# A change to a kernel

A Trainium2 kernel in raw Bass. Each change is traced through the code before it is run; then its result is given, and at the end why.

## The inputs

From the reference program:

~~~python
kernel_name = 'mk_gnn_resnorm_d2_gnn_r8_3d297f'
~~~

The reference program's inputs, by name, type and shape:

~~~text
x: float32 [6250, 256]
src: int32 [100000]
dst: int32 [100000]
L0_gnn_Wq: float32 [256, 256]
L0_gnn_Wk: float32 [256, 256]
L0_gnn_Wv: float32 [256, 256]
L0_gnn_ln_g: float32 [256]
L0_gnn_ln_b: float32 [256]
L0_gnn_W1: float32 [256, 1024]
L0_gnn_b1: float32 [1024]
L0_gnn_prelu_alpha: float32 [1024]
L0_gnn_W2: float32 [1024, 256]
L0_gnn_b2: float32 [256]
L1_gnn_W: float32 [256, 256]
L1_gnn_b: float32 [256]
~~~

## The kernel

This version passes the check below. Parts that the changes do not touch are left out, as marked.

~~~python
from contextlib import ExitStack
import concourse.bass as bass
from concourse import mybir
ALU = mybir.AluOpType
ACT = mybir.ActivationFunctionType
AX = mybir.AxisListType
F32 = mybir.dt.float32
BF16 = mybir.dt.bfloat16
I32 = mybir.dt.int32
P = 128
N_NODES, F, HEADS = 6250, 256, 8
DH = F // HEADS
# ... lines 13 to 18 left out
WINS = -(-N_NODES // P)
WINS_PAD = WINS + 1
# ... lines 21 to 23 left out
TROWS = 112
TPR = -(-TILES // TROWS)
TILES_PAD = TROWS * TPR
GS = 4
RING = 4
LAP = GS * RING
assert LAP * HEADS == P
SLOTS = -(-(TILES + WINS - 1) // (2 * LAP)) * 2 * LAP
SLOTS_TAB = -(-SLOTS // P) * P
SC = SLOTS_TAB // P
# ... lines 34 to 39 stand in the diff
    if not isinstance(value, int) or value > 0:
        eng.wait_ge(sem, value)
def laps(eng, body, count):
# ... lines 43 to 46 left out
class Shared:
    def __init__(self, nc, life):
        self.nc, self.life = nc, life
    def sb(self, name, shape, dt, life):
        return life.enter_context(self.nc.sbuf_tensor(name, shape, dt))
    def ps(self, name, shape, dt, life):
        return life.enter_context(self.nc.psum_tensor(name, shape, dt))
    def sem(self, name):
        return self.life.enter_context(self.nc.semaphore(name))
def build(nc, x, xT, edges, wqkv, ln_g, ln_b, w1, b1, alpha, w2, b2, wT, bl, out):
    with ExitStack() as top:
# ... lines 58 to 67 left out
        e.neg_loc = e.sb("neg_loc", [P, SLOTS_TAB], F32, top)
        e.win_at = e.sb("win_at", [P, SLOTS_TAB], I32, top)
        e.iota_f = e.sb("iota_f", [P, P], F32, top)
        e.ident_f = e.sb("ident_f", [P, P], F32, top)
# ... lines 72 to 85 stand in the diff
                e.row_ones = e.sb("row_ones", [TROWS, 1], F32, edge_life)
                e.thr = e.sb("thr", [TROWS, WINS + 1], F32, edge_life)
# ... lines 88 to 101 left out
def build_tables(nc, e):
    with ExitStack() as ctx:
# ... lines 104 to 107 left out
        wcol = e.sb("wcol", [WINS, 8], F32, ctx)
        begun = e.sb("begun", [WINS, SLOTS_TAB], F32, ctx)
        ended = e.sb("ended", [WINS, SLOTS_TAB], F32, ctx)
        own = e.sb("own", [WINS, SLOTS_TAB], F32, ctx)
# ... lines 112 to 121 left out
        end_diag = e.sb("end_diag", [P, 2, SC, P], F32, ctx)
        end_key = e.sb("end_key", [P, 2, SLOTS_TAB], F32, ctx)
# ... lines 124 to 129 stand in the diff
        ps_t = e.ps("ps_t", [P, 4, 4, P], F32, ctx)
        ed_out = e.sem("ed_out")
        tab_d = e.sem("tab_d")
        tab_pe = e.sem("tab_pe")
        tab_a = e.sem("tab_a")
# ... lines 135 to 157 left out
        def _(dve):
            done = [0]
            def step(ins):
                done[0] += 1
                ins.then_inc(tab_d, 1)
                dve.wait_ge(tab_d, done[0])
            step(dve.tensor_copy(edge_dst[:], ed[:, :, P::P - 1]))
            step(dve.tensor_tensor(past_last[:], e.thr[:, 0:WINS].unsqueeze(1).to_broadcast([TROWS, TPR, WINS]),
                                   edge_dst[:, :, 1:2].to_broadcast([TROWS, TPR, WINS]), ALU.is_gt))
            step(dve.tensor_tensor(past_first[:], e.thr[:, 1:WINS + 1].unsqueeze(1).to_broadcast([TROWS, TPR, WINS]),
# ... lines 168 to 174 stand in the diff
            step(dve.tensor_tensor(wcol[:, 5:6], wcol[:, 0:1], wcol[:, 3:4], ALU.subtract))
            step(dve.tensor_scalar(begun[:], e.slot_row[:], wcol[:, 3:4], None, ALU.is_ge))
            step(dve.tensor_scalar(ended[:], e.slot_row[:], wcol[:, 4:5], None, ALU.is_ge))
            step(dve.tensor_tensor(own[:], begun[:], ended[:], ALU.subtract))
# ... lines 179 to 188 left out
            step(dve.scalar_tensor_tensor(key[:], got[:, :, P:2 * P], 1.0, in_both[:], ALU.add, ALU.mult))
            step(dve.tensor_tensor(e.cut[:, :, 1:P], key[:, :, 1:P], key[:, :, 0:P - 1], ALU.not_equal))
            step(dve.tensor_scalar(e.cut[:, :, 1:P], e.cut[:, :, 1:P], -BIG, None, ALU.mult))
# ... lines 192 to 202 stand in the diff
            step(dve.tensor_tensor(picked[:].rearrange("p e (l s) -> p e l s", s=LAP),
                                   end_key[:].rearrange("p e (l s) -> p e l s", s=LAP),
                                   e.slot_sel[:].unsqueeze(1).unsqueeze(1).to_broadcast([P, 2, SLOTS_TAB // LAP, LAP]),
# ... lines 206 to 381 left out
                def step(ins):
                    k[0] += 1
                    ins.then_inc(sort_d, 1)
                    dve.wait_ge(sort_d, base + k[0])
# ... lines 386 to 459 left out
QB = 5
QLAPS = WINS_PAD // (2 * QB)
Q_SCALE = float(F) ** -0.5
def project(nc, e):
    assert WINS_PAD % (2 * QB) == 0 and Q_SCALE == 2.0 ** -4
    with ExitStack() as ctx:
        xt = e.sb("xt", [P, 2, FC, QB * P], F32, ctx)
        w_sb = e.sb("w_sb", [P, FC, 3 * F], F32, ctx)
        kv_sb = e.sb("kv_sb", [P, 2, QB, 2 * F], F32, ctx)
        ps_kv = e.ps("ps_kv", [P, 2, 512], F32, ctx)
# ... lines 470 to 475 stand in the diff
        consts = e.sem("consts")
        xt_in = [e.sem("xt_in0"), e.sem("xt_in1")]
        projected = e.sem("projected")
# ... lines 479 to 484 stand in the diff
        @block.sync
        def _(sp):
            def load(i, b):
                wait(sp, projected, (2 * i + b - 1) * QB)
                sp.dma_start(xt[:, b], xT_v[:, :, bass.ds((2 * i + b) * (QB * P), QB * P)]).then_inc(xt_in[b], 16)
            def store(i, b):
                sp.wait_ge(kv_copied, (2 * i + b + 1) * QB)
                sp.dma_start(kv_v[:, bass.ds((2 * i + b) * QB, QB), :], kv_sb[:, b]).then_inc(kv_stored[b], 16)
# ... lines 493 to 507 left out
        def _(pool):
# ... lines 509 to 511 left out
            pool.iota(e.slot_row[:], [[1, SLOTS_TAB]], base=0, channel_multiplier=0,
                      allow_small_or_imprecise_dtypes=True).then_inc(consts, 1)
            pool.iota(e.slot_col[:], [[P, SC]], base=0, channel_multiplier=1,
                      allow_small_or_imprecise_dtypes=True).then_inc(consts, 1)
            pool.memset(e.cut[:], 0.0).then_inc(consts, 1)
            pool.iota(e.iota_f[:], [[1, P]], base=0, channel_multiplier=0,
                      allow_small_or_imprecise_dtypes=True).then_inc(consts, 1)
            pool.memset(e.ident_f[:], 0.0).then_inc(consts, 1)
            pool.memset(e.head_eq[:], 1.0).then_inc(consts, 1)
# ... lines 521 to 527 stand in the diff
                               channel_multiplier=1).then_inc(consts, 1)
            pool.affine_select(e.head_eq[:].rearrange("p (h s) -> p h s", s=LAP),
# ... lines 530 to 541 stand in the diff
                for b in range(2):
                    pe.wait_ge(xt_in[b], 16 * (i + 1))
                    for m in range(QB):
                        done = (2 * i + b) * QB + m
                        par = (b * QB + m) % 2
                        wait(pe, kv_copied, done - 1)
                        wait(pe, q_kept, done - 1)
# ... lines 549 to 551 left out
                        for c in range(FC):
                            mm = pe.matmul(ps_q[:, par, 0:F], xt[:, b, c, m * P:(m + 1) * P], w_sb[:, c, 2 * F:],
# ... lines 554 to 558 left out
        def _(act):
            def lap(i, last):
                for b in range(2):
                    wait(act, kv_stored[b], 16 * i)
                    for m in range(QB):
                        done = (2 * i + b) * QB + m
                        par = (b * QB + m) % 2
                        act.wait_ge(projected, done + 1)
                        act.activation(kv_sb[:, b, m, :], ps_kv[:, par, :], ACT.Copy).then_inc(kv_copied, 1)
            laps(act, lap, QLAPS)
        @block.vector
        def _(dve):
            def lap(i, last):
# ... lines 572 to 579 stand in the diff
                    done[0] += 1
                    ins.then_inc(falls_d, 1)
                    dve.wait_ge(falls_d, done[0])
                dst = e.ed[:, :, P:2 * P]
                last = TROWS - 1
# ... lines 585 to 604 left out
def following(i, par, by):
    return (i + (par + by) // 2, (par + by) % 2)
def ahead(i, par, g, by):
    n = par * RING + g + by
    return (i + n // (2 * RING), n // RING % 2, n % RING)
def edge_attention(nc, e):
# ... lines 611 to 617 stand in the diff
        cut = e.sb("cut_in", [P, 2, P + 1], F32, ctx)
        runs = e.sb("runs", [P, 2 * P], F32, ctx)
# ... lines 620 to 622 left out
        spread = e.sb("spread", [P, ENDS], F32, ctx)
        cand = e.sb("cand", [P, 2, ENDS], F32, ctx)
# ... lines 625 to 643 stand in the diff
        t_far = e.sem("t_far")
        hot_t_made = e.sem("hot_t_made")
        q_picked = e.sem("q_picked")
# ... lines 647 to 658 left out
        below_made = e.sem("below_made")
        exps_put = e.sem("exps_put")
# ... lines 661 to 679 stand in the diff
            def load_loc(i, par):
                wait(sp, hot_t_made, RING * (2 * i + par - 1))
                sp.dma_start(loc_all[:, par].rearrange("p g r -> p (g r)"),
                             loc_laps[bass.ds(2 * i + par, 1), :].to_broadcast([P, LAP * P])).then_inc(loc_in[par], 16)
            def turn(i, par, left):
                if left > 1:
                    load_loc(*following(i, par, 2))
                wait(sp, m_made, 2 * i + par - 1)
                for h in range(HEADS):
                    sp.dma_start(cut[h * LAP:(h + 1) * LAP, par, :],
                                 e.cut_rows[bass.ds((2 * i + par) * LAP, LAP), :]).then_inc(cut_in[par], 16)
            load_loc(0, 0)
            load_loc(0, 1)
# ... lines 693 to 705 stand in the diff
                    wait(pool, summed, GS * (n - 2 * RING + 1))
                    pool.sem_inc(pool_turns, 1)
                    for j in range(GS):
                        pool.indirect_dma_start(out=kv[:, par, g, j, 0:2 * F], out_offset=None, in_=e.kv_rows[:, :],
                                                in_offset=bass.IndirectOffsetOnAxis(ap=e.stage[:, par, g, j:j + 1],
# ... lines 711 to 748 stand in the diff
                act.sem_inc(act_turns, 1)
                act.activation(node_hot[:], e.iota_f[:], ACT.Abs,
                               bias=e.neg_first_loc[:, bass.ds(lap, 1)]).then_inc(first_far, 1)
                act.wait_ge(first_far, lap + 1)
                act.activation(node_hot[:], node_hot[:], ACT.Relu, bias=1.0, scale=-1.0).then_inc(first_marked, 1)
            def exps(i, par):
                lap = 2 * i + par
# ... lines 756 to 761 stand in the diff
                if left > 1:
# ... lines 763 to 790 stand in the diff
                dve.wait_ge(q_picked, 2 * group_no(i, par, g) + half + 1)
                rows = kv[:, par, g, 2 * half:2 * half + 2, 0:F]
                dve.tensor_tensor(rows, rows, ps_q[:, half], ALU.mult).then_inc(multiplied, 1)
            def score_group(i, par, g):
                n = group_no(i, par, g)
                if g == 0:
                    wait(dve, below_made, 2 * i + par - 1)
                dve.wait_ge(multiplied, 2 * n + 2)
                dve.tensor_reduce(score[:, par, :, g * GS:(g + 1) * GS].rearrange("p h j -> p j h"),
                                  kv[:, par, g, :, 0:F].rearrange("p j (h d) -> p j h d", d=DH),
# ... lines 801 to 819 stand in the diff
                dve.wait_ge(score_turned, lap + 1)
                dve.tensor_tensor_scan(run, cut[:, par, 0:P], turned_score, -BIG, ALU.add,
                                       ALU.max).then_inc(lap_d, 1)
                dve.tensor_tensor_scan(run_b[:, ::-1], cut[:, par, P:0:-1], turned_score[:, ::-1], -BIG, ALU.add,
                                       ALU.max).then_inc(lap_d, 1)
            def spread_own(i, par):
                dve.wait_ge(lap_d, LAP_STEPS * (2 * i + par) + 2)
                dve.tensor_tensor(spread[:, 0:2 * LAP].rearrange("p (e s) -> p e s", s=LAP),
                                  e.slot_sel[:].unsqueeze(1).to_broadcast([P, 2, LAP]),
                                  runs[:, P - 1:P + 1].unsqueeze(2).to_broadcast([P, 2, LAP]),
                                  ALU.mult).then_inc(spread_made, 1)
# ... lines 831 to 848 left out
            def keep_last(i, par):
                dve.wait_ge(m_made, 2 * i + par + 1)
                dve.tensor_tensor(spread[:, ENDS - 1:ENDS], top_m[:, P - 1:P], e.slot_sel[:, LAP - 1:LAP],
                                  ALU.mult).then_inc(rescale_d, 1)
            def drop_rows(i, par):
                dve.wait_ge(drop_exp, 2 * i + par + 1)
                own = e.ident_f[:, 0:P:LAP]
                dve.scalar_tensor_tensor(head_drop[:], own, drop[:, 1:2], own, ALU.mult,
# ... lines 857 to 862 stand in the diff
            def take_rescale(i, par):
                dve.wait_ge(node_dropped, 2 * i + par + 1)
# ... lines 865 to 929 stand in the diff
            for g in range(RING):
                multiply_half(0, 0, g, 0)
# ... lines 932 to 939 left out
            maxima(0, 0)
            score_group(0, 1, 0)
# ... lines 942 to 954 stand in the diff
                    pe.reg_load(regs, e.win_at[0:1, bass.ds(n * GS, GS)])
                    pe.wait_ge(hot_t_made, n + 1)
# ... lines 957 to 980 stand in the diff
                pe.matmul(all_ends, e.head_eq[:], spread[:], start=True, stop=True).then_inc(ends_spread, 1)
            def turn_m(i, par):
                lap = 2 * i + par
                pe.wait_ge(m_made, lap + 1)
                pe.transpose(turned_m, top_m[:], e.ident_f[:]).then_inc(m_turned, 1)
# ... lines 986 to 1006 stand in the diff
                if left > 1:
# ... lines 1008 to 1014 stand in the diff
                for half in range(2):
                    pick_half(*ahead(0, 0, n, 0), half)
# ... lines 1017 to 1021 left out
def edge_mean(nc, e):
    with ExitStack() as ctx:
        r_buf = e.sb("r_buf", [P, RING, GS, F], F32, ctx)
        hot = e.sb("hot", [P, 2, GS, P], F32, ctx)
        ps_sum = e.ps("ps_mean", [P, 2, GS, 512], F32, ctx)
        staged = e.sem("r_staged")
        rows_in = [e.sem(f"r_rows_in{g}") for g in range(RING)]
        pool_turns = e.sem("r_pool_turns")
        act_turns = e.sem("r_act_turns")
        cleared = e.sem("r_cleared")
        far = e.sem("r_far")
        hot_made = e.sem("r_hot_made")
        summed = e.sem("r_summed")
        added = e.sem("r_added")
# ... lines 1036 to 1078 left out
        def _(dve):
            regs = [dve.alloc_register(f"mean_win{j}") for j in range(GS)]
            def lap(i, last):
                for g in range(RING):
                    n = i * RING + g
                    dve.reg_load(regs, e.win_at[0:1, bass.ds(n * GS, GS)])
                    for j in range(GS):
# ... lines 1086 to 1094 stand in the diff
        def _(pe):
            def lap(i, last):
                for g in range(RING):
# ... lines 1098 to 1100 left out
                    wait(pe, added, GS * (n - 1))
# ... lines 1102 to 1117 left out
def node_ffn(nc, e):
    with ExitStack() as ctx:
# ... lines 1120 to 1162 left out
        block = ctx.enter_context(nc.Block())
        x_v = e.x.rearrange("(w p) f -> p w f", p=P)
# ... lines 1165 to 1171 stand in the diff
        def _(sp):
            def load_x(n, par, nw):
                wait(sp, rst_made, n - 1)
                sp.dma_start(x1_s[:, bass.ds(2 * n, nw), :], x_v[:, bass.ds(2 * n, nw), :]).then_inc(x_ld[par], 16)
# ... lines 1176 to 1179 left out
            sp.dma_start(rows[:, 0, :], e.ln_g.to_broadcast([P, F])).then_inc(par_in, 16)
# ... lines 1181 to 1205 left out
        def _(dve):
            STEPS = 28
            def period(n, post_nw, mid_nw, pre_nw, par):
                base = STEPS * (n + 2)
                k = [0]
                def step(ins):
                    k[0] += 1
                    ins.then_inc(vec_d, 1)
                    return k[0]
# ... lines 1215 to 1310 left out
                if post_nw:
                    need(y_at)
                    for w in range(post_nw):
                        ins = dve.tensor_scalar(x1_s[:, bass.ds(2 * (n - 1) + w, 1), :].rearrange("p w f -> p (w f)"),
                                                y[:, w, :], mv3[:, w, 0:1], mv3[:, w, 3:4], ALU.subtract, ALU.mult)
                    ins.then_inc(x1_made, 1)
                assert k[0] <= STEPS
                if k[0] < STEPS:
                    dve.sem_inc(vec_d, STEPS - k[0])
            def body(n, par, nw, nxt, nxt2):
                first_one = isinstance(n, int) and n == 0
# ... lines 1322 to 1328 stand in the diff
            dve.reciprocal(e.cnt_rec[:], e.cnt_rec[:]).then_inc(neg_made, 1)
            dve.wait_ge(neg_made, 3)
# ... lines 1331 to 1335 left out
        def _(act):
            act.wait_ge(neg_made, 1)
            def relus(n, nw, chunks):
                for hc in chunks:
# ... lines 1340 to 1342 left out
                    act.activation(relu_p[:, hc, 0:nw * P], ps_h[:, hc % 4, 0:nw * P], ACT.Relu,
                                   bias=cols[:, 0, hc:hc + 1])
                    act.activation(relu_n[:, hc, 0:nw * P], ps_h[:, hc % 4, 0:nw * P], ACT.Relu,
                                   bias=neg[:, 0, hc:hc + 1], scale=-1.0).then_inc(relu_d, 1)
# ... lines 1347 to 1408 left out
def node_out(nc, e):
    with ExitStack() as ctx:
        wt_sb = e.sb("wt_sb", [P, FC, F], F32, ctx)
        bl_row = e.sb("bl_row", [P, 1, F], F32, ctx)
        mean = e.sb("mean", [P, 2, 2, F], F32, ctx)
# ... lines 1414 to 1452 left out
        def _(dve):
            STEPS = 9
            def period(n, par, nw, prev_nw):
                k = [0]
                def step(ins):
                    k[0] += 1
                    ins.then_inc(vec_d, 1)
                    return k[0]
# ... lines 1461 to 1491 left out
                dve.sem_inc(vec_d, STEPS - k[0])
# ... lines 1493 to 1498 left out
        def _(act):
            def take_mean(n, par, nw):
# ... lines 1501 to 1507 stand in the diff
                act.wait_ge(mean_turned, n + 1)
                wait(act, y_mm, n - 1)
                act.activation(mean_t[:, par, :, 0:nw * P], ps_tr[:, par, :, 0:nw * P],
                               ACT.Copy).then_inc(mean_copied, 1)
            def body(n, par, nw, nxt, nxt2):
# ... lines 1513 to 1517 left out
                act.activation(mv[:, par, 0:nw, 2:3], mv[:, par, 0:nw, 1:2], ACT.Sqrt,
                               bias=e.eps_col[:]).then_inc(std_ready, 1)
# ... lines 1520 to 1583 left out
~~~

## The check

Each version is built for the chip and then run in the instruction-level simulator with its race detector on. The run must end, and the outputs must be finite and agree with the reference within bounds. A version can fail by a data race, a semaphore race, a deadlock, NaN or inf, wrong values, a read of memory that it has not written, or a refusal by the build. The simulator fills memory that was never written with NaN and refuses most reads of bytes that still belong to an earlier tile.

## Change 1, to the kernel above

~~~diff
--- before.py
+++ after.py
@@ -34,6 +34,11 @@
 LAPS = SLOTS // LAP
 AW = F + HEADS + 1
 RW = F + AW
+PLANES = 3
+NW = PLANES * F // 2
+BANKS = 4
+BANK = 512
+assert NW >= AW and BANKS == 4
 ENDS = 2 * LAP + 1
 assert SC <= 8 and SLOTS % (2 * LAP) == 0 and SLOTS_TAB >= SLOTS + LAP and TILES_PAD >= TILES
 def wait(eng, sem, value):
@@ -72,14 +77,19 @@
         e.neg_part = e.sb("neg_part", [P, 1], F32, top)
         e.eps_col = e.sb("eps_col", [P, 1], F32, top)
         e.stage = e.sb("stage", [P, 2, RING, GS], I32, top)
-        e.acc = e.sb("acc", [P, WINS_PAD * AW], F32, top)
+        e.nodes = e.sb("nodes", [P, (1 + WINS_PAD) * NW], F32, top)
+        e.q_planes = e.nodes[:].bitcast(BF16)
         with ExitStack() as life:
             e.head_eq = e.sb("head_eq", [P, P], F32, life)
             e.slot_sel = e.sb("slot_sel", [P, LAP], F32, life)
             e.apart = e.sb("apart", [P, LAPS, 2, ENDS], BF16, life)
             e.goes_on = e.sb("goes_on", [P, LAPS], F32, life)
             e.neg_first_loc = e.sb("neg_first_loc", [P, LAPS], F32, life)
-            e.q_all = e.sb("q_all", [P, WINS_PAD * F], F32, life)
+            e.ident_b = e.sb("ident_b", [P, P], BF16, life)
+            e.zero_b = e.sb("zero_b", [P, AW], BF16, life)
+            e.own_bank = e.sb("own_bank", [1, SLOTS_TAB], I32, life)
+            e.next_bank = e.sb("next_bank", [1, SLOTS_TAB], I32, life)
+            e.past_bank = e.sb("past_bank", [1, SLOTS_TAB], I32, life)
             with ExitStack() as edge_life:
                 e.ed = e.sb("ed", [TROWS, TPR, 2 * P], I32, edge_life)
                 e.descents = e.sb("descents", [TROWS, 1], F32, edge_life)
@@ -124,6 +134,7 @@
         picked = e.sb("picked", [P, 2, SLOTS_TAB], F32, ctx)
         own_key = e.sb("own_key", [P, 2, SLOTS_TAB // LAP], F32, ctx)
         first_win = e.sb("first_win", [P, LAPS], F32, ctx)
+        win_after = e.sb("win_after", [1, SLOTS_TAB], I32, ctx)
         ps_w = e.ps("ps_w", [P, 512], F32, ctx)
         ps_s = e.ps("ps_s", [P, 512], F32, ctx)
         ps_row = e.ps("ps_row", [P, 2, 512], F32, ctx)
@@ -168,7 +179,7 @@
                                    edge_dst[:, :, 0:1].to_broadcast([TROWS, TPR, WINS]), ALU.is_gt))
             dve.wait_ge(tab_pe, 1)
             step(dve.tensor_copy(wcol[:, 0:2], ps_w[0:WINS, 0:2]))
-            step(dve.tensor_tensor(wcol[:, 2:3], wcol[:, 1:2], wcol[:, 0:1], ALU.subtract))
+            step(dve.tensor_scalar(wcol[:, 2:3], wcol[:, 1:2], wcol[:, 0:1], 1.0, ALU.subtract, ALU.max))
             dve.wait_ge(tab_pe, 2)
             step(dve.tensor_copy(wcol[:, 3:4], ps_w[0:WINS, 2:3]))
             step(dve.tensor_tensor(wcol[:, 4:5], wcol[:, 3:4], wcol[:, 2:3], ALU.add))
@@ -192,11 +203,18 @@
             step(dve.tensor_tensor(end_diag[:], e.ident_f[:].unsqueeze(1).unsqueeze(1).to_broadcast([P, 2, SC, P]),
                                    key[:, :, P - 1::1 - P].rearrange("p c e -> p e c").unsqueeze(3).to_broadcast(
                                        [P, 2, SC, P]), ALU.mult))
+            dve.wait_ge(tab_a, 3)
+            win = e.win_at[0:1, :]
+            step(dve.tensor_scalar(win_after[:], win, 1.0, None, ALU.add))
+            step(dve.tensor_scalar(e.own_bank[:], win, BANKS - 1, None, ALU.bitwise_and))
+            step(dve.tensor_scalar(e.next_bank[:], win_after[:], BANKS - 1, None, ALU.bitwise_and))
+            step(dve.tensor_scalar(e.past_bank[:], e.next_bank[:], BANKS // 2, None, ALU.bitwise_xor))
             dve.wait_ge(tab_pe, 5)
             for b in range(2):
                 cols = slice(b * 4 * P, min((b + 1) * 4, SC) * P)
                 flat = ps_t[:, 2 + b].rearrange("p a b -> p (a b)")[:, 0:cols.stop - cols.start]
                 step(dve.tensor_scalar(e.neg_loc[:, cols], flat, -1.0, None, ALU.mult))
+            step(dve.tensor_copy(e.ident_b[:], e.ident_f[:]))
             step(dve.tensor_reduce(e.slot_sel[:], e.ident_f[:].rearrange("p (h s) -> p s h", s=LAP),
                                    AX.X, ALU.add))
             dve.wait_ge(tab_a, 9)
@@ -470,6 +488,7 @@
         ps_q = e.ps("ps_q", [P, 2, 512], F32, ctx)
         tile_next = e.sb("tile_next", [TROWS, P], I32, ctx)
         falls = e.sb("falls", [TROWS, TPR, P], F32, ctx)
+        q_left = e.sb("q_left", [P, 2, F], F32, ctx)
         w_in = e.sem("w_in")
         edges_in = e.sem("edges_in")
         falls_d = e.sem("falls_d")
@@ -479,6 +498,7 @@
         kv_copied = e.sem("kv_copied")
         kv_stored = [e.sem("kv_stored0"), e.sem("kv_stored1")]
         q_kept = e.sem("q_kept")
+        q_split = e.sem("q_split")
         block = ctx.enter_context(nc.Block())
         xT_v = e.xT.rearrange("(c p) n -> p c n", p=P)
         kv_v = e.kv_rows.rearrange("(w p) f -> p w f", p=P)
@@ -521,7 +541,8 @@
             pool.memset(e.eps_col[:], EPS).then_inc(consts, 1)
             pool.iota(e.neg_part[:], [[0, 1]], base=0, channel_multiplier=-1,
                       allow_small_or_imprecise_dtypes=True).then_inc(consts, 1)
-            pool.wait_ge(consts, 10)
+            pool.memset(e.zero_b[:], 0.0).then_inc(consts, 1)
+            pool.wait_ge(consts, 11)
             pool.affine_select(e.tri[:], e.ones[0:WINS, 0:WINS], [[1, WINS]], ALU.is_gt, 0.0, base=0,
                                channel_multiplier=-1).then_inc(consts, 1)
             pool.affine_select(e.ident_f[:], e.ident_f[:], [[-1, P]], ALU.not_equal, 1.0, base=0,
@@ -530,12 +551,11 @@
                                e.head_eq[:].rearrange("p (h s) -> p h s", s=LAP),
                                [[-LAP, HEADS], [0, LAP]], ALU.is_ge, 0.0, base=0,
                                channel_multiplier=1).then_inc(consts, 1)
-            pool.wait_ge(consts, 13)
+            pool.wait_ge(consts, 14)
             pool.affine_select(e.head_eq[:].rearrange("p (h s) -> p h s", s=LAP),
                                e.head_eq[:].rearrange("p (h s) -> p h s", s=LAP),
                                [[LAP, HEADS], [0, LAP]], ALU.is_ge, 0.0, base=LAP - 1,
                                channel_multiplier=-1).then_inc(consts, 1)
-            pool.memset(e.acc[:], 0.0).then_inc(consts, 1)
         @block.tensor
         def _(pe):
             def lap(i, last):
@@ -572,8 +592,17 @@
                 for t in range(2 * QB):
                     done = 2 * QB * i + t
                     dve.wait_ge(projected, done + 1)
-                    dve.tensor_scalar(e.q_all[:, bass.ds(done * F, F)], ps_q[:, t % 2, 0:F], Q_SCALE, None,
-                                      ALU.mult).then_inc(q_kept, 1)
+                    high, mid, low = (e.q_planes[:, bass.ds((done + 1) * (PLANES * F) + k * F, F)] for k in range(PLANES))
+                    left = q_left[:, t % 2]
+                    dve.tensor_scalar(high, ps_q[:, t % 2, 0:F], Q_SCALE, None, ALU.mult).then_inc(q_split, 1)
+                    dve.wait_ge(q_split, 3 * done + 1)
+                    dve.scalar_tensor_tensor(left, ps_q[:, t % 2, 0:F], Q_SCALE, high, ALU.mult,
+                                             ALU.subtract).then_inc(q_split, 1)
+                    dve.wait_ge(q_split, 3 * done + 2)
+                    dve.sem_inc(q_kept, 1)
+                    dve.tensor_copy(mid, left).then_inc(q_split, 1)
+                    dve.wait_ge(q_split, 3 * done + 3)
+                    dve.tensor_tensor(low, left, mid, ALU.subtract)
             def mark_falls():
                 done = [0]
                 def step(ins):
@@ -611,7 +640,7 @@
     with ExitStack() as ctx:
         kv = e.sb("kv", [P, 2, RING, GS, RW], F32, ctx)
         loc_all = e.sb("loc_all", [P, 2, RING, GS * P], BF16, ctx)
-        hot_t = e.sb("hot_t", [P, 2, GS, P], F32, ctx)
+        hot_t = e.sb("hot_t", [P, 2, RING, GS, P], BF16, ctx)
         hot_m = e.sb("hot_m", [P, 2, GS, P], F32, ctx)
         score = e.sb("score", [P, 2, HEADS, LAP], F32, ctx)
         below = e.sb("below", [P, HEADS, LAP], F32, ctx)
@@ -625,19 +654,22 @@
         end_max = e.sb("end_max", [P, 2], F32, ctx)
         drop = e.sb("drop", [P, 2], F32, ctx)
         node_hot = e.sb("node_hot", [P, P], F32, ctx)
+        rescale = e.sb("rescale", [P, HEADS], F32, ctx)
         head_drop = e.sb("head_drop", [P, HEADS], F32, ctx)
-        rescale = e.sb("rescale", [P, HEADS], F32, ctx)
         ps_lap = e.ps("ps_lap", [P, 512], F32, ctx)
         ps_q = e.ps("ps_q2", [P, 2, 2, F], F32, ctx)
-        ps_sum = e.ps("ps_sum", [P, GS, 512], F32, ctx)
+        ps_hot = e.ps("ps_hot", [P, 2, GS, P], BF16, ctx)
+        ps_sum = e.ps("ps_sum", [P, BANKS * BANK], F32, ctx)
         turned_score = ps_lap[:, 0:P]
         turned_m = ps_lap[:, P:2 * P]
         all_ends = ps_lap[:, 2 * P:2 * P + ENDS]
-        node_drop = ps_lap[:, 3 * P:3 * P + HEADS]
+        node_drop = ps_lap[:, 2 * P + ENDS:2 * P + ENDS + HEADS]
+        shown_exps = ps_lap[:, 3 * P:4 * P].rearrange("p (h s) -> p s h", s=LAP)
         staged = e.sem("staged")
         rows_in = [[e.sem(f"rows_in{b}{g}") for g in range(RING)] for b in range(2)]
         pool_turns = e.sem("pool_turns")
         act_turns = e.sem("act_turns")
+        exps_shown = e.sem("exps_shown")
         cut_in = [e.sem("cut_in0"), e.sem("cut_in1")]
         cleared = e.sem("cleared")
         loc_in = [e.sem("loc_in0"), e.sem("loc_in1")]
@@ -661,19 +693,20 @@
         drop_rows_made = e.sem("drop_rows_made")
         node_dropped = e.sem("node_dropped")
         rescale_d = e.sem("rescale_d")
-        m_far = e.sem("m_far")
+        banks_cleared = e.sem("banks_cleared")
+        hot_turned = e.sem("hot_turned")
         hot_m_made = e.sem("hot_m_made")
         weighed = e.sem("weighed")
-        last_weighed = e.sem("last_weighed")
         summed = e.sem("summed")
-        added = e.sem("added")
+        moved_out = e.sem("moved_out")
         block = ctx.enter_context(nc.Block())
         def group_no(i, par, g):
             return (2 * i + par) * RING + g
         def weigh(eng, par, g):
             rows = kv[:, par, g, :, F:2 * F].rearrange("p j (h d) -> p j h d", d=DH)
-            exps = kv[:, par, g, :, 2 * F:2 * F + HEADS].unsqueeze(3).to_broadcast([P, GS, HEADS, DH])
+            exps = shown_exps[:, g * GS:(g + 1) * GS, :].unsqueeze(3).to_broadcast([P, GS, HEADS, DH])
             return eng.tensor_tensor(rows, rows, exps, ALU.mult)
+        RESCALE_STEPS = 4
         loc_laps = e.loc_rows.rearrange("(l s) r -> l (s r)", s=LAP)
         @block.sync
         def _(sp):
@@ -693,13 +726,7 @@
             edge_laps(sp, turn)
         @block.gpsimd
         def _(pool):
-            def weigh_last(i, par):
-                pool.wait_ge(exps_put, 2 * i + par + 1)
-                pool.sem_inc(pool_turns, 1)
-                weigh(pool, par, RING - 1).then_inc(last_weighed, 1)
             def turn(i, par, left):
-                if not isinstance(i, int) or i > 0:
-                    weigh_last(i - 1, par)
                 for g in range(RING):
                     n = group_no(i, par, g)
                     pool.wait_ge(staged, 2 * i + par + 1)
@@ -711,38 +738,44 @@
                                                                                     axis=0)
                                                 ).then_inc(rows_in[par][g], 16)
             edge_laps(pool, turn)
-            weigh_last(LAPS // 2 - 1, 0)
-            weigh_last(LAPS // 2 - 1, 1)
         @block.scalar
         def _(act):
+            win_regs = [act.alloc_register(f"past_win{j}") for j in range(GS)]
+            bank_regs = [act.alloc_register(f"past_bank{j}") for j in range(GS)]
             def stage_lap(i, par):
                 for g in range(RING):
                     wait(act, rows_in[par][g], 16 * GS * i)
                 act.sem_inc(act_turns, 1)
                 act.activation(e.stage[:, par].rearrange("p g j -> p (g j)"),
                                e.src_idx[:, bass.ds((2 * i + par) * LAP, LAP)], ACT.Copy).then_inc(staged, 1)
-            def make_hot(i, par, g, hot, far, made, free_sem, free_value):
-                n = group_no(i, par, g)
-                wait(act, free_sem, free_value)
-                act.sem_inc(act_turns, 1)
-                for j in range(GS):
-                    ins = act.activation(hot[:, g % 2, j, :], e.iota_f[:], ACT.Abs,
-                                         bias=e.neg_loc[:, bass.ds(n * GS + j, 1)])
-                ins.then_inc(far, 1)
-                act.wait_ge(far, n + 1)
-                act.activation(hot[:, g % 2], hot[:, g % 2], ACT.Relu, bias=1.0, scale=-1.0).then_inc(made, 1)
-            def hot_for_score(i, par, g):
+            def measure_hot(i, par, g):
                 n = group_no(i, par, g)
                 if g == 0:
                     act.wait_ge(loc_in[par], 16 * (i + 1))
-                wait(act, q_picked, 2 * (n - 1))
+                wait(act, hot_turned, n + 1 - 2 * RING)
                 act.sem_inc(act_turns, 1)
-                row = hot_t[:, g % 2].rearrange("p j e -> p (j e)")
-                act.activation(row, loc_all[:, par, g], ACT.Abs, bias=e.neg_part[:]).then_inc(t_far, 1)
+                act.activation(hot_t[:, par, g].rearrange("p j e -> p (j e)"), loc_all[:, par, g], ACT.Abs,
+                               bias=e.neg_part[:]).then_inc(t_far, 1)
+            def mark_hot(i, par, g):
+                n = group_no(i, par, g)
                 act.wait_ge(t_far, n + 1)
-                act.activation(row, row, ACT.Relu, bias=1.0, scale=-1.0).then_inc(hot_t_made, 1)
-            def hot_for_sum(i, par, g):
-                make_hot(i, par, g, hot_m, m_far, hot_m_made, summed, GS * (group_no(i, par, g) - 1))
+                act.activation(hot_t[:, par, g], hot_t[:, par, g], ACT.Relu, bias=1.0,
+                               scale=-1.0).then_inc(hot_t_made, 1)
+            def copy_turned(i, par, g):
+                n = group_no(i, par, g)
+                act.wait_ge(hot_turned, n + 1)
+                wait(act, summed, GS * (n - 1))
+                act.activation(hot_m[:, g % 2], ps_hot[:, g % 2], ACT.Copy).then_inc(hot_m_made, 1)
+            def move_out(i, par, g, j):
+                n = group_no(i, par, g)
+                if j == 0:
+                    act.reg_load(win_regs, e.win_at[0:1, bass.ds(n * GS, GS)])
+                    act.reg_load(bank_regs, e.past_bank[0:1, bass.ds(n * GS, GS)])
+                win = act.snap(win_regs[j], min_val=0, max_val=WINS_PAD - 1)
+                bank = act.snap(bank_regs[j], min_val=0, max_val=BANKS - 1)
+                wait(act, summed, GS * n + j)
+                act.activation(e.nodes[:, bass.ds(win * NW, AW)], ps_sum[:, bass.ds(bank * BANK, AW)],
+                               ACT.Copy).then_inc(moved_out, 1)
             def mark_first(i, par):
                 lap = 2 * i + par
                 wait(act, node_dropped, lap)
@@ -756,6 +789,7 @@
                 act.wait_ge(dropped, lap + 1)
                 act.activation(drop[:, 1:2], drop[:, 0:1], ACT.Exp).then_inc(drop_exp, 1)
                 act.wait_ge(below_made, lap + 1)
+                act.activation(shown_exps, below[:].rearrange("p h s -> p s h"), ACT.Exp).then_inc(exps_shown, 1)
                 act.activation(kv[:, par].rearrange("p g j w -> p (g j) w")[:, :, 2 * F:2 * F + HEADS],
                                below[:].rearrange("p h s -> p s h"), ACT.Exp).then_inc(exps_put, 1)
             def turn(i, par, left):
@@ -763,28 +797,35 @@
                     stage_lap(*following(i, par, 2))
                 for g in range(RING):
                     after = RING * (left + 1) - 1 - g
+                    move_out(i, par, g, 0)
                     if after >= 7:
-                        hot_for_score(*ahead(i, par, g, 7))
-                    if after >= 1:
-                        hot_for_sum(*ahead(i, par, g, 1))
+                        measure_hot(*ahead(i, par, g, 7))
+                    move_out(i, par, g, 1)
+                    if after >= 7:
+                        mark_hot(*ahead(i, par, g, 7))
                     if left and g == 1:
                         mark_first(*following(i, par, 1))
+                    move_out(i, par, g, 2)
+                    if after >= 1:
+                        copy_turned(*ahead(i, par, g, 1))
+                    move_out(i, par, g, 3)
                 if left:
                     exps(*following(i, par, 1))
             stage_lap(0, 0)
             stage_lap(0, 1)
             for n in range(7):
-                hot_for_score(*ahead(0, 0, n, 0))
-            hot_for_sum(0, 0, 0)
+                measure_hot(*ahead(0, 0, n, 0))
+                mark_hot(*ahead(0, 0, n, 0))
+            copy_turned(0, 0, 0)
             mark_first(0, 0)
             act.wait_ge(cleared, 2)
             exps(0, 0)
+            act.wait_ge(banks_cleared, 1)
             edge_laps(act, turn)
         @block.vector
         def _(dve):
-            regs = [dve.alloc_register(f"sum_win{j}") for j in range(GS)]
-            lap_reg = dve.alloc_register("lap_win")
-            LAP_STEPS, RESCALE_STEPS = 5, 4
+            lap_reg = dve.alloc_register("lap_bank")
+            LAP_STEPS = 5
             def multiply_half(i, par, g, half):
                 if half == 0:
                     dve.wait_ge(rows_in[par][g], 16 * GS * (i + 1))
@@ -801,19 +842,8 @@
                                   AX.X, ALU.add).then_inc(scored, 1)
             def weigh_group(i, par, g):
                 if g == 0:
-                    dve.wait_ge(exps_put, 2 * i + par + 1)
+                    dve.wait_ge(exps_shown, 2 * i + par + 1)
                 weigh(dve, par, g).then_inc(weighed, 1)
-            def add_slot(i, par, g, j):
-                n = group_no(i, par, g)
-                if j == 0:
-                    dve.reg_load(regs, e.win_at[0:1, bass.ds(n * GS, GS)])
-                win = dve.snap(regs[j], min_val=0, max_val=WINS_PAD - 1)
-                dve.wait_ge(summed, GS * n + j + 1)
-                wait(dve, added, GS * n + j)
-                if g == 0 and j == 0:
-                    dve.wait_ge(rescale_d, RESCALE_STEPS * (2 * i + par) + 4)
-                dst = e.acc[:, bass.ds(win * AW, AW)]
-                dve.tensor_tensor(dst, dst, ps_sum[:, j, 0:AW], ALU.add).then_inc(added, 1)
             def own_ends(i, par):
                 lap = 2 * i + par
                 dve.wait_ge(cut_in[par], 16 * HEADS * (i + 1))
@@ -857,6 +887,8 @@
                                          ALU.subtract).then_inc(drop_rows_made, 1)
             def take_maxima(i, par):
                 dve.wait_ge(m_turned, 2 * i + par + 1)
+                dve.wait_ge(node_dropped, 2 * i + par + 1)
+                wait(dve, exps_put, 2 * i + par)
                 dve.tensor_tensor(below[:].rearrange("p h s -> p (h s)"),
                                   score[:, par].rearrange("p h s -> p (h s)"),
                                   turned_m, ALU.subtract).then_inc(below_made, 1)
@@ -865,65 +897,51 @@
                 dve.tensor_scalar(rescale[:], node_drop, 1.0, None, ALU.add).then_inc(rescale_d, 1)
             def bring_down(i, par):
                 lap = 2 * i + par
-                dve.reg_load(lap_reg, e.win_at[0:1, bass.ds(lap * LAP, 1)])
-                win = dve.snap(lap_reg, min_val=0, max_val=WINS_PAD - 1)
+                dve.reg_load(lap_reg, e.own_bank[0:1, bass.ds(lap * LAP, 1)])
+                bank = dve.snap(lap_reg, min_val=0, max_val=BANKS - 1)
+                wait(dve, summed, LAP * lap)
                 dve.wait_ge(rescale_d, RESCALE_STEPS * lap + 2)
-                wait(dve, added, LAP * lap)
-                sums = e.acc[:, bass.ds(win * AW, F)].rearrange("p (h d) -> p h d", d=DH)
+                sums = ps_sum[:, bass.ds(bank * BANK, F)].rearrange("p (h d) -> p h d", d=DH)
                 dve.tensor_tensor(sums, sums, rescale[:].unsqueeze(2).to_broadcast([P, HEADS, DH]),
                                   ALU.mult).then_inc(rescale_d, 1)
-                exps = e.acc[:, bass.ds(win * AW + F, HEADS)]
+                exps = ps_sum[:, bass.ds(bank * BANK + F, HEADS)]
                 dve.tensor_tensor(exps, exps, rescale[:], ALU.mult).then_inc(rescale_d, 1)
             def turn(i, par, left):
                 nxt = following(i, par, 1)
                 last = RING - 1
-                for g in range(RING):
-                    far = g > 0 and RING * (left + 1) - 1 - g >= RING + 1
-                    if g > 0:
-                        if left:
-                            score_group(*nxt, g)
-                        add_slot(i, par, g - 1, 0)
+                weigh_group(i, par, 0)
+                bring_down(i, par)
+                for g in range(1, RING):
+                    far = left > 1 or (left and g < last)
+                    if left:
+                        score_group(*nxt, g)
+                    if g == last:
+                        weigh_group(i, par, g)
                     if far:
                         multiply_half(*ahead(i, par, g, RING + 1), 0)
-                    if g > 0:
-                        if left and g == last:
-                            own_ends(*nxt)
-                        add_slot(i, par, g - 1, 1)
+                    if left and g == last:
+                        own_ends(*nxt)
                     if far:
                         multiply_half(*ahead(i, par, g, RING + 1), 1)
-                    if g > 0:
-                        if left and g == last:
-                            spread_own(*nxt)
-                        add_slot(i, par, g - 1, 2)
                     if g < last:
                         weigh_group(i, par, g)
-                    elif left > 1:
-                        score_group(*following(i, par, 2), 0)
-                    if g == 0:
-                        bring_down(i, par)
-                    else:
-                        add_slot(i, par, g - 1, 3)
+                if left:
+                    spread_own(*nxt)
+                if left > 1:
+                    score_group(*following(i, par, 2), 0)
                 if left:
                     candidates(*nxt)
-                add_slot(i, par, last, 0)
-                if left:
                     ends_max(*nxt)
-                add_slot(i, par, last, 1)
-                if left:
                     maxima(*nxt)
                 if left > 1:
                     multiply_half(*following(i, par, 2), 1, 0)
                 if left:
                     drop_rows(*nxt)
                     keep_last(*nxt)
-                add_slot(i, par, last, 2)
-                if left:
+                    take_rescale(*nxt)
                     take_maxima(*nxt)
-                add_slot(i, par, last, 3)
                 if left > 1:
                     multiply_half(*following(i, par, 2), 1, 1)
-                if left:
-                    take_rescale(*nxt)
             dve.memset(kv[:, :, :, :, RW - 1:RW], 1.0).then_inc(cleared, 1)
             dve.memset(spread[:], 0.0).then_inc(cleared, 1)
             dve.wait_ge(cleared, 2)
@@ -942,13 +960,25 @@
             multiply_half(0, 1, 1, 0)
             drop_rows(0, 0)
             keep_last(0, 0)
+            take_rescale(0, 0)
             take_maxima(0, 0)
             multiply_half(0, 1, 1, 1)
-            take_rescale(0, 0)
             edge_laps(dve, turn)
         @block.tensor
         def _(pe):
             regs = [pe.alloc_register(f"pick_win{j}") for j in range(GS)]
+            own_regs = [pe.alloc_register(f"own_bank{j}") for j in range(GS)]
+            next_regs = [pe.alloc_register(f"next_bank{j}") for j in range(GS)]
+            def clear_bank(bank):
+                return pe.matmul(ps_sum[:, bass.ds(bank * BANK, AW)], e.zero_b[:, 0:P], e.zero_b[:], start=True,
+                                 stop=True)
+            def turn_hot(i, par, g):
+                n = group_no(i, par, g)
+                pe.wait_ge(hot_t_made, n + 1)
+                wait(pe, hot_m_made, n - 1)
+                for j in range(GS):
+                    mm = pe.transpose(ps_hot[:, g % 2, j, :], hot_t[:, par, g, j, :], e.ident_b[:])
+                mm.then_inc(hot_turned, 1)
             def pick_half(i, par, g, half):
                 n = group_no(i, par, g)
                 if half == 0:
@@ -957,24 +987,35 @@
                 wait(pe, multiplied, 2 * n + half - 1)
                 for j in range(2 * half, 2 * half + 2):
                     win = pe.snap(regs[j], min_val=0, max_val=WINS_PAD - 1)
-                    mm = pe.matmul(ps_q[:, half, j % 2, :], hot_t[:, g % 2, j, :],
-                                   e.q_all[:, bass.ds(win * F, F)], start=True, stop=True)
+                    for k in range(PLANES):
+                        mm = pe.matmul(ps_q[:, half, j % 2, :], hot_t[:, par, g, j, :],
+                                       e.q_planes[:, bass.ds(win * (PLANES * F) + (PLANES + k) * F, F)],
+                                       start=(k == 0), stop=(k == PLANES - 1))
                 mm.then_inc(q_picked, 1)
+            def sum_half(i, par, g, half):
+                n = group_no(i, par, g)
+                if half == 0:
+                    pe.reg_load(own_regs, e.own_bank[0:1, bass.ds(n * GS, GS)])
+                    pe.reg_load(next_regs, e.next_bank[0:1, bass.ds(n * GS, GS)])
+                    pe.wait_ge(hot_m_made, n + 1)
+                    pe.wait_ge(weighed, (2 * i + par) * RING + g + 1)
+                    if g == 0:
+                        pe.wait_ge(exps_put, 2 * i + par + 1)
+                        pe.wait_ge(rescale_d, RESCALE_STEPS * (2 * i + par + 1))
+                for j in range(2 * half, 2 * half + 2):
+                    own = pe.snap(own_regs[j], min_val=0, max_val=BANKS - 1)
+                    after = pe.snap(next_regs[j], min_val=0, max_val=BANKS - 1)
+                    wait(pe, moved_out, GS * n + j - 1)
+                    clear_bank(after)
+                    pe.matmul(ps_sum[:, bass.ds(own * BANK, AW)], hot_m[:, g % 2, j, :], kv[:, par, g, j, F:RW],
+                              start=False, stop=True, skip_group_check=True).then_inc(summed, 1)
             def sum_group(i, par, g):
-                n = group_no(i, par, g)
-                pe.wait_ge(hot_m_made, n + 1)
-                if g < RING - 1:
-                    pe.wait_ge(weighed, (2 * i + par) * (RING - 1) + g + 1)
-                else:
-                    pe.wait_ge(last_weighed, 2 * i + par + 1)
-                for j in range(GS):
-                    wait(pe, added, GS * (n - 1) + j + 1)
-                    pe.matmul(ps_sum[:, j, 0:AW], hot_m[:, g % 2, j, :], kv[:, par, g, j, F:RW],
-                              start=True, stop=True).then_inc(summed, 1)
+                sum_half(i, par, g, 0)
+                sum_half(i, par, g, 1)
             def turn_score(i, par):
                 lap = 2 * i + par
                 pe.wait_ge(scored, RING * (lap + 1))
-                wait(pe, below_made, lap)
+                wait(pe, weighed, RING * lap)
                 pe.transpose(turned_score, score[:, par].rearrange("p h s -> p (h s)"), e.ident_f[:]).then_inc(score_turned, 1)
             def spread_ends(i, par):
                 pe.wait_ge(spread_made, 2 * i + par + 1)
@@ -986,21 +1027,29 @@
             def drop_nodes(i, par):
                 pe.wait_ge(drop_rows_made, 2 * i + par + 1)
                 pe.wait_ge(first_marked, 2 * i + par + 1)
-                pe.wait_ge(below_made, 2 * i + par + 1)
                 pe.matmul(node_drop, node_hot[:], head_drop[:], start=True, stop=True).then_inc(node_dropped, 1)
             def turn(i, par, left):
                 nxt = following(i, par, 1)
-                for g in range(RING):
+                for g in range(RING - 1):
                     after = RING * (left + 1) - 1 - g
-                    if left and g == RING - 1:
-                        turn_score(*nxt)
                     if g > 0 and after >= 6:
                         pick_half(*ahead(i, par, g, 6), 0)
-                    if left and g == RING - 1:
-                        spread_ends(*nxt)
-                    if g > 0 and after >= 6:
                         pick_half(*ahead(i, par, g, 6), 1)
-                    sum_group(i, par, g)
+                    sum_half(i, par, g, 0)
+                    turn_hot(*ahead(i, par, g, 1))
+                    sum_half(i, par, g, 1)
+                last = RING - 1
+                if left:
+                    turn_score(*nxt)
+                if left > 1:
+                    pick_half(*ahead(i, par, last, 6), 0)
+                sum_half(i, par, last, 0)
+                if left:
+                    spread_ends(*nxt)
+                    turn_hot(*ahead(i, par, last, 1))
+                sum_half(i, par, last, 1)
+                if left > 1:
+                    pick_half(*ahead(i, par, last, 6), 1)
                 if left:
                     turn_m(*nxt)
                     drop_nodes(*nxt)
@@ -1008,7 +1057,12 @@
                     pick_half(*following(i, par, 2), 2, 0)
                     pick_half(*following(i, par, 2), 2, 1)
             pe.wait_ge(cleared, 2)
+            for bank in range(BANKS):
+                mm = clear_bank(bank)
+            mm.then_inc(banks_cleared, 1)
             for n in range(6):
+                if n == 1:
+                    turn_hot(0, 0, 0)
                 if n == RING + 1:
                     turn_score(0, 0)
                     spread_ends(0, 0)
@@ -1086,9 +1140,9 @@
                         win = dve.snap(regs[j], min_val=0, max_val=WINS_PAD - 1)
                         dve.wait_ge(summed, GS * n + j + 1)
                         wait(dve, added, GS * n + j)
-                        dst = e.acc[:, bass.ds(win * AW, F)]
+                        dst = e.nodes[:, bass.ds(win * NW + NW, F)]
                         dve.tensor_tensor(dst, dst, ps_sum[:, g % 2, j, 0:F], ALU.add).then_inc(added, 1)
-            dve.memset(e.acc[:], 0.0).then_inc(cleared, 1)
+            dve.memset(e.nodes[:].rearrange("p (w a) -> p w a", a=NW)[:, 1:WINS_PAD + 1, 0:F], 0.0).then_inc(cleared, 1)
             dve.wait_ge(cleared, 1)
             laps(dve, lap, LAPS)
         @block.tensor
@@ -1165,7 +1219,7 @@
         x1_v = e.x1_rows.rearrange("(w p) f -> p w f", p=P)
         x1_s = e.x1_all[:].rearrange("p (w f) -> p w f", f=F)
         def sums(n, nw):
-            return e.acc[:, bass.ds(2 * n * AW, nw * AW)].rearrange("p (w a) -> p w a", a=AW)
+            return e.nodes[:, bass.ds(2 * n * NW + NW, nw * NW)].rearrange("p (w a) -> p w a", a=NW)
         def roots_of(post_nw, pre_nw):
             return slice(0 if post_nw else 2, 2 + pre_nw if pre_nw else post_nw)
         @block.sync
@@ -1322,7 +1376,7 @@
                 period(n, 0 if first_one else 2, nxt, nxt2, par)
             dve.wait_ge(par_in, 16 * 5)
             dve.tensor_scalar(neg[:], cols[:], -1.0, None, ALU.mult).then_inc(neg_made, 1)
-            a = e.acc[:].rearrange("p (w a) -> p w a", a=AW)
+            a = e.nodes[:, NW:].rearrange("p (w a) -> p w a", a=NW)
             dve.tensor_scalar(e.cnt_rec[:].unsqueeze(2), a[:, 0:WINS, AW - 1:AW], 1.0, None,
                               ALU.max).then_inc(neg_made, 1)
             dve.wait_ge(neg_made, 2)
@@ -1501,7 +1555,7 @@
                 wait(act, mean_turned, n - 1)
                 act.sem_inc(mean_turns, 1)
                 for w in range(nw):
-                    ins = act.activation(mean[:, par, w, :], e.acc[:, bass.ds((2 * n + w) * AW, F)], ACT.Copy,
+                    ins = act.activation(mean[:, par, w, :], e.nodes[:, bass.ds((2 * n + w + 1) * NW, F)], ACT.Copy,
                                          scale=e.cnt_rec[:, bass.ds(2 * n + w, 1)])
                 ins.then_inc(mean_made, 1)
             def copy_turned(n, par, nw):
~~~

### Trace

**Step 1. Hunks in order.**
- Constants: PLANES 3, NW 384, BANKS 4, BANK 512.
- `acc` and `q_all` become one `nodes` [P, 51*384] F32 with a BF16 view `q_planes`. `ident_b`, `zero_b` and three I32 bank tables are added.
- `build_tables`: `win_after`, window slot count at least 1, five more `step`s.
- `project`: `q_left`, `q_split`, `zero_b` memset, `consts` 11 and 14, `acc` memset gone.
- `edge_attention`: `hot_t` BF16 with 8 group slots, new `ps_hot`, `ps_sum` as 4 banks, `shown_exps` in `ps_lap`. Pool weighing and `add_slot` are removed. `move_out`, `copy_turned`, `turn_hot` and `clear_bank` are added.
- `edge_mean`, `node_ffn`, `node_out`: indices into `nodes`.

**Step 2. Space.** PSUM in attention: `ps_lap` 1, `ps_q` 2, `ps_hot` 2\*4\*128\*2 = 2048 bytes = 1, `ps_sum` 4; that is 8 banks, exactly full. SBUF: `nodes` is 78336 bytes against 53000 + 51200. The three tables cost a few KiB each and `hot_t` grows by 4096, so attention shrinks. In `node_ffn` the top-level share grows by 25336 bytes; its other tiles are left out, so no total can be formed.

**Step 3. Does a sum land on a q still needed?** Window v has its planes at F32 offset (v+1)\*384. `past_bank` = ((win+1)&3)^2 = (win-1)&3, and `move_out` writes `win * NW`, the slot of window win-1. For win 0, bank 3 (zeros) goes to slot 0, which nobody reads. `move_out` of slot s waits `summed` >= s. Slots of win-1 are all earlier; their sums follow their picks on PE, whose matmuls complete in order. The overwritten planes are dead by then.

**Step 4. Are windows skipped?** A window without edges once took zero slots, and a jump of two would lose a bank. `..., 1.0, ALU.subtract, ALU.max)` gives it one. Total slots stay at most TILES + WINS - 1, since a window that took zero slots shares no tile. Window 48 needs a later slot with win 49 to be moved out. TILES itself is left out; with TROWS 112 and a count near 782, 830 rounds to 832 and two such slots exist. The exact count is not printed.

**Step 5. Bank reuse in `ps_sum`.** At slot s PE waits `moved_out` >= s-1, so moves 0..s-2 are finished. Move s-1 may run with w = win(s-1): it reads bank w-1, while PE touches w, w+1 or w+1, w+2; all differ modulo 4. Move s reads win(s)-1, also separate. Bank w-1 is first cleared at a slot with win w+2. At least one slot of w+1 lies between, so the last reader is at most s-2. The wait is exact.

**Step 6. Accumulation bits.** `clear_bank` uses `start=True`, writes zeros in 265 columns and leaves their bits set. The sum uses `start=False`, so it adds. The clear of the next bank cannot affect the own bank, because the zero region is one bank. In `pick_half`, j=1's start clears bits of a finished j=0 group in the same bank, and data stays.

**Step 7. `bring_down` against the others.** DVE writes the own bank of slot 16\*lap after `summed` >= 16\*lap. PE resumes only at `rescale_d` >= 4\*(lap+1); per lap the increments are `keep_last`, `take_rescale` and two in `bring_down`, which is 4. ACT reads win-1 or earlier, another bank. On lap 0, `take_rescale` waits `node_dropped`, issued on PE after the initial clears. `banks_cleared` guards ACT.

**Step 8. Does `ps_hot` collide?** Both halves share one bank, and `turn_hot` n waits only `hot_m_made` >= n-1, which leaves copy n-1 possibly running. However, `sum_half(i, par, g, 0)` stands before `turn_hot(... 1)` and waits `hot_m_made` >= (n-1)+1. Copy n-1 is complete before the transpose. The Trainium skill's PSUM page names same-bank access by two engines as an error; this earlier wait prevents it, last group included.

**Step 9. `ps_lap` shared by three engines.** Columns: 0:128, 128:256, 256:289, 289:297, 384:512, no overlap. `turn_score` waits `weighed` >= 4\*lap, so no weigh reads the bank then. `spread_made` follows both scans. `turn_m` follows `m_made`. `take_maxima` waits `node_dropped`, so PE is quiet. `take_rescale` precedes it on the same FIFO, so `below_made` covers both reads before ACT writes `shown_exps`. `exps_put` >= lap protects `below`. Each DVE instruction takes at most one PSUM tensor.

**Step 10. `hot_t` reuse.** `measure_hot` n waits `hot_turned` >= n-7, so group n-8 is turned. Its pick ran earlier on PE, as picks lead by six groups. `hot_m` reuse waits `summed` >= 4\*(n-1), correct for two buffers. BF16 keeps integers to 256 exact, so the marks stay 0 or 1.

**Step 11. Deadlock, middle trip with first group N.** ACT g=0 makes hot N+7; PE g=1 picks N+7 and needs half 0 of N+6 multiplied. DVE g=1 does that, q_picked N+6 coming from the previous turn. At g=3, DVE weighs before `own_ends`, and PE's `turn_score` needs only that weigh and the scores. `spread_ends` comes after half the sums, while DVE reaches `spread_own` freely. ACT reaches `exps` after the first sum of `sum_half` 1, then `drop_rows`, `drop_nodes`, `take_rescale`, `take_maxima` follow. With left=1, pick N+7 and multiply N+6, N+7 match; with left=0 only sums and turns remain on PE. In the prologue `copy_turned(0,0,0)` needs the turn at n==1, present. Lines 1017 to 1021 are left out, so the prologue's `drop_nodes` place is unseen.

**Step 12. `project`.** `high`, `left`, `mid` are each waited before use. `sem_inc(q_kept)` follows the wait for `left`, the last PSUM read. `low(t)` reads `q_left[t%2]`, rewritten at t+2 after waits on t+1's later results in the same FIFO. `consts`: 11, +3 = 14, total still 15.

**Step 13. Tables.** The new steps read `win_at` after `tab_a` >= 3; the ACT lines that write it are left out. Five extra `tab_d` counts would disturb later constant waits on other engines, also left out. Nothing printed shows such a wait after `end_diag`.

**Step 14. Repeated `move_out` writes.** Two neighbouring slots of one window write the same `nodes` bytes on ACT with no wait between. ACT is strict FIFO and the values are equal; a read-after-write is absent. The hazard is limited to how the detector judges write after write.

**Step 15. Later phases.** `sums`, `cnt_rec` and `node_out` all use (window+1)\*384; the count stays at column 264. The `edge_mean` memset covers slots 1 to 50, columns 0:256, all it accumulates into.

**Step 16. Weighing.** No certain fault appears. The riskiest new access is `clear_bank(after)` against ACT's read of a past bank, closed by `wait(pe, moved_out, GS * n + j - 1)`. Remaining risk lies in unseen `tab_a`/`tab_d` waits, `node_ffn` space and Step 14. The forecast is a pass.

Verdict before the run: it passes the check (chance of passing: 75 in 100).

### Result

The version failed with a data race.

~~~text
RaceCondition: Single-core race (core 0)
WRITE(nodes) without proper synchronization with prior op WRITE(nodes) which is Activation instruction #84, but this WRITE is only synchronized with Activation instructions through #82.
Prior Instruction I-2084 : ACT Activation out=[dt.float32@nodes_set:R[Activation_tmp_2082][[19584, 128], [1, 265]]] in=[dt.float32@ps_sum_set:R[Activation_tmp_2076][[2048, 128], [1, 265]], 0, 1, 0] func=ActivationFunctionType.Copy  update:S[moved_out]++1
Current Instruction I-2104 : ACT Activation out=[dt.float32@nodes_set:R[Activation_tmp_2102][[19584, 128], [1, 265]]] in=[dt.float32@ps_sum_set:R[Activation_tmp_2096][[2048, 128], [1, 265]], 0, 1, 0] func=ActivationFunctionType.Copy  update:S[moved_out]++1
~~~

## Trying a fix

Step 14 found this fault: I-2084 (Activation #84) and I-2104 are both `move_out` writes of 265 `nodes` columns, the later ordered only through #82. Its `summed` wait reaches moves two slots back at best, so it needs `moved_out` >= `GS * n + j`.

~~~diff
--- before.py
+++ after.py
@@ -775,4 +775,5 @@
                 bank = act.snap(bank_regs[j], min_val=0, max_val=BANKS - 1)
                 wait(act, summed, GS * n + j)
+                wait(act, moved_out, GS * n + j)
                 act.activation(e.nodes[:, bass.ds(win * NW, AW)], ps_sum[:, bass.ds(bank * BANK, AW)],
                                ACT.Copy).then_inc(moved_out, 1)
~~~

Move s now waits for all s earlier moves, so rewrites of one window's `nodes` columns are ordered, and so are the increments of `moved_out`. Those moves stand earlier on ACT and depend on nothing later, so no deadlock arises. No tile or register is added, and the counts that PE waits for stay unchanged. What remains is a second fault that this early race may have hidden in the new bank, exponent or table code. Chance of passing: 73 in 100.

The patched version passed the check.

The run confirms the added wait, though the patched version was not run on a chip. It cures the fault with a real completion order between the moves. "Two slots back at best" is false: through PE's `GS * n + j - 1`, the `summed` wait reaches three slots back, moves 0 to s-3. No other printed place needs the same repair.

## Why change 1 failed

The race detector's report decides: except between two PE matmuls, which complete in order (different row tiles of one tiling mode apart), the later of two overlapping writes must be ordered after the completion of the earlier, even on one engine. Before the change, `wait(dve, added, GS * n + j)` in `add_slot` ordered each write.

A chip would likely not be harmed, by the code. All moves of one window copy bank `(win-1) & 3`, finished before them and uncleared until window w+2; `bring_down` touches only the own bank. Other windows lie 384 columns apart against 265 written.

The trace in hindsight. Step 14 went wrong. It found the exact pair, "Two neighbouring slots of one window write the same `nodes` bytes on ACT with no wait between", and then set it aside because ACT is strict FIFO and the values are equal. Both facts bear on the chip's result, but neither gives the completion wait that the race detector asks for.

The kernel showed the convention in print. DVE's removed `add_slot` waited on its own engine's semaphore, and `edge_mean` still does. Listing the waits of the removed block would have shown that `move_out` has no counterpart.

Step 5 computed PE's wait correctly, moves 0 to s-2 at slot s, but used it only for PSUM banks. Carried back through `summed` to ACT it proves moves 0 to s-3, short of the previous two. Step 16's "No certain fault appears" is false for this check. It ranked `clear_bank` as riskiest and left Step 14 as residual risk, although the overlap itself is certain wherever one window holds neighbouring slots.

To carry over. When two writes other than two PE matmuls, which complete in order (different row tiles of one tiling mode apart), may overlap, as in a repeated copy to a register-held address, check that the later one is ordered after the earlier one's completion, even on the same engine and with equal values. A wait on the engine's own semaphore or a chain through another engine can give that order. Trace the chain and count which earlier writes it really proves.
